# A change to a kernel

A Trainium2 kernel in Tile for eight cores. Each change is traced through the code before it is run; then its result is given, and at the end why.

## The inputs

From the reference program:

~~~python
kernel_name = 'mk_adaln_d1_jaxref_r8_c0fe92'
~~~

The reference program's inputs, by name, type and shape, before any split over the cores:

~~~text
L0_attn_hidden_states: bfloat16 [1, 2048, 512]
L0_attn_W_in: bfloat16 [2048, 512]
L0_attn_conv_w: bfloat16 [1024, 4]
L0_attn_conv_b: bfloat16 [1024]
L0_attn_Wx: bfloat16 [64, 1024]
L0_attn_dt_ln_w: bfloat16 [32]
L0_attn_b_ln_w: bfloat16 [16]
L0_attn_c_ln_w: bfloat16 [16]
L0_attn_Wdt: bfloat16 [1024, 32]
L0_attn_dt_bias: bfloat16 [1024]
L0_attn_A: bfloat16 [1024, 16]
L0_attn_D_param: bfloat16 [1024]
L0_attn_W_out: bfloat16 [512, 1024]
L0_ffn_W: bfloat16 [512, 512]
L0_ffn_b: bfloat16 [512]
L0_ffn_A: bfloat16 [512, 32]
L0_ffn_Bmat: bfloat16 [32, 512]
L0_ffn_LiMEs: bfloat16 [8, 32]
L0_c: bfloat16 [1, 512]
L0_wmod: bfloat16 [512, 3072]
~~~

## The kernel

This version passes the check below.

~~~python
from concourse import mybir
import concourse.bass as bass
from concourse.libnrt import CoreAddress
from concourse.replica_groups import get_dma_mask_from_physical, logical_to_physical_core_id
AF = mybir.ActivationFunctionType
OP = mybir.AluOpType
AX = mybir.AxisListType
ET = mybir.EngineType
BF = mybir.dt.bfloat16
F32 = mybir.dt.float32
H, D, N, R, L = 512, 1024, 16, 32, 2048
NCORE = 8
DC = D // NCORE
CHUNKS = [(0, 256), (256, 768), (1024, 1024)]
BLK = [256, 384, 512]
SHARD = ("core_a", "core_b", "hbm")
def input_shard_spec():
    return {
        "L0_attn_conv_w": (SHARD, None),
        "L0_attn_conv_b": (SHARD,),
        "L0_attn_Wx": (None, SHARD),
        "L0_attn_Wdt": (SHARD, None),
        "L0_attn_dt_bias": (SHARD,),
        "L0_attn_A": (SHARD, None),
        "L0_attn_D_param": (SHARD,),
        "L0_attn_W_out": (SHARD, None),
        "L0_ffn_W": (SHARD, None),
        "L0_ffn_b": (SHARD,),
        "L0_ffn_Bmat": (None, SHARD),
    }
def kernel(tc, ins, outs):
    nc = tc.nc
    G = [list(range(8))]
    x = ins["L0_attn_hidden_states"]
    out = outs[0]
    pid = nc.partition_id()
    from contextlib import ExitStack
    with ExitStack() as es:
        cp = es.enter_context(tc.sbuf_pool(name="const", bufs=1))
        wk = es.enter_context(tc.sbuf_pool(name="work", bufs=2))
        big = es.enter_context(tc.sbuf_pool(name="big", bufs=1))
        rg = es.enter_context(tc.sbuf_pool(name="ring", bufs=3))
        ps = es.enter_context(tc.psum_pool(name="ps", bufs=3))
        psw = es.enter_context(tc.psum_pool(name="psw", bufs=2))
        psx = es.enter_context(tc.psum_pool(name="psx", bufs=1))
        psy = es.enter_context(tc.psum_pool(name="psy", bufs=1))
        es.enter_context(tc.manual_schedule(engines={ET.PE, ET.Activation, ET.DVE, ET.Pool, ET.SP}))
        def row(ap1d):
            return ap1d.unsqueeze(0)
        def col(ap1d):
            return ap1d.unsqueeze(1)
        cpx = es.enter_context(tc.sbuf_pool(name="xch", bufs=1))
        moda = cpx.tile([128, 8, 2], F32, name="moda")
        hfall = big.tile([128, N * 514], BF, name="hfall", tag="hs")
        hf = []
        hf2 = big.tile([128, 4096], BF, name="hf2")
        for c, (base, T) in enumerate(CHUNKS):
            v = hf2[:] if c == 2 else hfall[:, base * 4:(base + T) * 4]
            hf.append(v.rearrange("p (r k a t) -> p r k a t", r=8, k=4, a=2))
        rps = [cpx.tile([64, 8, T // 8], BF, name=f"rp{c}") for c, (b_, T) in enumerate(CHUNKS)]
        bcd = [nc.dram_tensor(f"bcd{c}", [64, 2, 8, T // 16], BF) for c, (b_, T) in enumerate(CHUNKS)]
        dts = [cpx.tile([32, 2, 8, T // 16], BF, name=f"dt{c}") for c, (b_, T) in enumerate(CHUNKS)]
        plA = cpx.tile([128, 8, 512], BF, name="plA")
        plB = cpx.tile([128, 8, 424], BF, name="plB")
        yrs = [cpx.tile([128, 8, 128], BF, name=f"yr{g}") for g in range(2)]
        mr = cpx.tile([128, 8, 2], F32, name="mr")
        dsts = [[moda[:]], [hf[0]], [hf[1]], [hf[2]]]
        for c in range(3):
            dsts += [[rps[c][:]], [bcd[c][:, :, :, :], dts[c][:]]]
        dsts += [[plA[:]], [yrs[0][:]], [yrs[1][:]], [mr[:]], [plB[:]]]
        XMOD, XH, XA, XN, XW, XY, XM = 0, (1, 2, 3), (4, 6, 8), (5, 7, 9), (10, 14), (11, 12), 13
        cm = tc.collective(replica_groups=G, shared_outs=[d for l in dsts for d in l], sems=len(dsts))
        cc = cm.__enter__()
        def xsend(i, *sends):
            inc = 0
            for dst, src, kw in sends:
                inc += cc.remote_dma_broadcast_einops(dst, src, remote_sem=cc.sems[i], **kw)
            cc.wait_inc(cc.sems[i], inc, acquire=dsts[i])
        xt = [cp.tile([128, H], BF, name=f"xt{g}") for g in range(2)]
        own = [(0, 0), (0, 32), (1, 0)]
        for c, (base, T) in enumerate(CHUNKS):
            To = T // NCORE
            g, off = own[c]
            nc.sync.dma_start(out=xt[g][off:off + To, :], in_=x[0, bass.ds(pid * To + base, To), :])
        cT = cp.tile([128, 4], BF, name="cT")
        nc.scalar.dma_start(out=cT[:], in_=ins["L0_c"][0, :].rearrange("(k p) -> p k", p=128))
        wm = ins["L0_wmod"].rearrange("(k p) m -> p k m", p=128)
        wmc = cp.tile([128, 2, 4, 128], BF, name="wmc")
        for j in range(2):
            nc.scalar.dma_start(out=wmc[:, j, :, :], in_=wm[:, :, bass.ds(pid * 128 + 1536 * j, 128)])
        W_in = ins["L0_attn_W_in"]
        wnat = cp.tile([128, 2, H], BF, name="wnat")
        for j in range(2):
            nc.sync.dma_start(out=wnat[:, j, :], in_=W_in[bass.ds(pid * DC + D * j, DC), :])
        identf = cp.tile([128, 128], F32, name="identf")
        nc.gpsimd.memset(identf[:], 1.0)
        nc.gpsimd.affine_select(out=identf[:], in_=identf[:], compare_op=OP.is_equal, fill=0.0,
                                base=0, pattern=[[-1, 128]], channel_multiplier=1)
        ident = cp.tile([128, 128], BF, name="ident")
        nc.vector.tensor_copy(ident[:], identf[:])
        small = cp.tile([128, 4 + 1 + 1 + N], BF, name="small")
        nc.sync.dma_start(out=small[:, 0:4], in_=ins["L0_attn_conv_w"][:, :])
        nc.sync.dma_start(out=small[:, 4:5], in_=col(ins["L0_attn_conv_b"][:]))
        wx = cp.tile([64, DC], BF, name="wx")
        nc.sync.dma_start(out=wx[:], in_=ins["L0_attn_Wx"][:, :])
        nc.sync.dma_start(out=small[:, 5:6], in_=col(ins["L0_attn_D_param"][:]))
        nc.sync.dma_start(out=small[:, 6:6 + N], in_=ins["L0_attn_A"][:, :])
        wdt = cp.tile([128, R], BF, name="wdt")
        nc.sync.dma_start(out=wdt[:], in_=ins["L0_attn_Wdt"][:, :])
        dtb = cp.tile([1, DC], BF, name="dtb")
        nc.sync.dma_start(out=dtb[:], in_=row(ins["L0_attn_dt_bias"][:]))
        lnw = cp.tile([64, 1], BF, name="lnw")
        nc.gpsimd.dma_start(out=lnw[0:32, :], in_=col(ins["L0_attn_dt_ln_w"][:]))
        nc.gpsimd.dma_start(out=lnw[32:48, :], in_=col(ins["L0_attn_b_ln_w"][:]))
        nc.gpsimd.dma_start(out=lnw[48:64, :], in_=col(ins["L0_attn_c_ln_w"][:]))
        mhalf = cp.tile([128, 1], F32, name="mhalf")
        nc.gpsimd.memset(mhalf[:], -0.5)
        blk = cp.tile([64, 64], BF, name="blk")
        nc.gpsimd.memset(blk[:], 1.0 / 16)
        nc.gpsimd.memset(blk[0:32, 0:32], 1.0 / 32)
        nc.gpsimd.memset(blk[0:32, 32:64], 0.0)
        nc.gpsimd.memset(blk[32:64, 0:32], 0.0)
        nc.gpsimd.affine_select(out=blk[32:64, 32:48], in_=blk[32:64, 32:48], compare_op=OP.is_ge, fill=0.0,
                                base=15, pattern=[[0, 16]], channel_multiplier=-1)
        nc.gpsimd.affine_select(out=blk[32:64, 48:64], in_=blk[32:64, 48:64], compare_op=OP.is_ge, fill=0.0,
                                base=-16, pattern=[[0, 16]], channel_multiplier=1)
        def ln_stats(src):
            st = wk.tile([128, 6], F32, name="bnst")
            nc.vector.bn_stats(st[:], src[:])
            mv = wk.tile([128, 2], F32, name="bnmv")
            nc.vector.bn_aggr(mv[:], st[:])
            rs = wk.tile([128, 1], F32, name="bnrs")
            nc.vector.tensor_scalar(rs[:], mv[:, 1:2], 1e-5, None, OP.add)
            nc.gpsimd.tensor_tensor(rs[:], rs[:], mhalf[:, 0:1], OP.pow)
            return mv, rs
        def ln_apply(src, mv, rs, nb=1):
            xn = wk.tile([128, H], BF, name="xn")
            w = H // nb
            for b in range(nb):
                nc.vector.tensor_scalar(xn[:, b * w:(b + 1) * w], src[:, b * w:(b + 1) * w], mv[:, 0:1], rs[:],
                                        OP.subtract, OP.mult)
            return xn
        def transpose4(xn):
            p = ps.tile([128, 4, 128], BF, tag="m", name="ptr")
            for k in range(4):
                nc.tensor.transpose(p[:, k, :], xn[:, k * 128:(k + 1) * 128], ident[:])
            return p
        nc.scalar.preload_act_table_set("silu_and_others")
        ce = cp.tile([128, 4], F32, name="ce")
        nc.scalar.activation(ce[:], cT[:], AF.Silu)
        wo_n = cp.tile([64, D], BF, name="wo_n")
        wf_n = cp.tile([64, H], BF, name="wf_n")
        wmr = cp.tile([128, 4, 2, 64], BF, name="wmr")
        fa = cp.tile([128, 4, R], BF, name="fa")
        bro = cp.tile([1, 64], BF, name="bro")
        bmo = cp.tile([R, 64], BF, name="bmo")
        li = cp.tile([8, R], BF, name="li")
        nc.scalar.dma_start(out=wmr[:, :, 0, :], in_=wm[:, :, bass.ds(pid * 64 + 2 * H, 64)])
        nc.scalar.dma_start(out=wmr[:, :, 1, :], in_=wm[:, :, bass.ds(pid * 64 + 5 * H, 64)])
        nc.scalar.dma_start(out=wo_n[:], in_=ins["L0_attn_W_out"][:, :])
        nc.scalar.dma_start(out=wf_n[:], in_=ins["L0_ffn_W"][:, :])
        nc.scalar.dma_start(out=li[:], in_=ins["L0_ffn_LiMEs"][:, :])
        def tail_loads():
            nc.sync.dma_start(out=fa[:], in_=ins["L0_ffn_A"].rearrange("(k p) d -> p k d", p=128))
            nc.sync.dma_start(out=bro[:], in_=row(ins["L0_ffn_b"][:]))
            nc.sync.dma_start(out=bmo[:], in_=ins["L0_ffn_Bmat"][:, :])
        ones = cp.tile([128, 512], BF, name="ones")
        nc.vector.memset(ones[:], 1.0)
        eps6 = cp.tile([64, 1], F32, name="eps6")
        nc.vector.memset(eps6[:], 1e-6)
        eps5 = cp.tile([128, 1], F32, name="eps5")
        nc.vector.memset(eps5[:], 1e-5)
        upre = big.tile([128, 2, 2 + L // 2], BF, name="upre")
        nc.vector.memset(upre[:, :, 0:2], 0.0)
        S_tiles = [hfall[:, 4096:4096 + N * 130].rearrange("p (n t) -> p n t", n=N), big.tile([128, N, 386], BF, name="S1", tag="Sb")]
        nc.vector.memset(S_tiles[0][:, :, 0:1], 0.0)
        def hf_out(c, p):
            To = CHUNKS[c][1] // NCORE
            off = own[c][1]
            ho = wk.tile([128, 4, 2, To // 2], BF, name=f"ho{c}", bufs=1)
            nc.vector.tensor_copy(ho[:], p[:, :, off:off + To].rearrange("p k (t a) -> p k a t", a=2))
            return ho
        def hf_view(c, k):
            return hf[c][:, :, k, :, :].rearrange("p r a t -> p a r t")
        def h_send(c, ho):
            xsend(XH[c], (hf[c], ho[:], dict(repeat="R p k a t -> S p R k a t")))
        def warm(n):
            pwm = psw.tile([128, 512], F32, name="w")
            for i in range(n):
                nc.tensor.matmul(pwm[:], ident[:], ones[:], start=True, stop=True)
        warm(7)
        st0 = ln_stats(xt[0])
        scv = cp.tile([128, 4], BF, name="scv")
        nc.vector.tensor_copy(scv[:], ce[:])
        st1 = ln_stats(xt[1])
        pmod = ps.tile([128, 2], F32, tag="m", name="pmod")
        for j in range(2):
            for k in range(4):
                nc.tensor.matmul(pmod[:, j:j + 1], wmc[:, j, k, :], scv[:, k:k + 1], start=(k == 0), stop=(k == 3))
        mown = cp.tile([128, 2], F32, name="mown")
        nc.vector.tensor_copy(mown[:], pmod[:])
        xsend(XMOD, (moda[:], mown[:], dict(repeat="R p e -> S p R e")))
        warm(2)
        xn0 = ln_apply(xt[0], *st0)
        p0 = transpose4(xn0)
        ho0 = hf_out(0, p0)
        h_send(0, ho0)
        ho1 = hf_out(1, p0)
        h_send(1, ho1)
        wTr = cp.tile([128, 2, 4, 128], BF, name="wTr")
        def w_in(j, copy):
            p = ps.tile([128, 4, 128], BF, tag="m", name="ptr")
            for k in range(4):
                nc.tensor.transpose(p[:, k, :], wnat[:, j, k * 128:(k + 1) * 128], ident[:])
            copy(wTr[:, j, :, :], p[:])
        w_in(0, nc.scalar.copy)
        xn1 = ln_apply(xt[1], *st1)
        smf = cp.tile([128, 6 + N], F32, name="smf")
        nc.vector.tensor_copy(smf[:], small[:, 0:6 + N])
        ncb = cp.tile([128, 1], F32, name="ncb")
        nc.vector.tensor_scalar(ncb[:], small[:, 4:5], -1.0, None, OP.mult)
        ca1 = cp.tile([128, 4], F32, name="ca1")
        nc.vector.tensor_scalar(ca1[:], moda[:, 4:8, 0], 1.0, None, OP.add)
        wT = cp.tile([128, 2, 4, 128], BF, name="wT")
        for k in range(4):
            nc.vector.tensor_scalar(wT[:, 0, k, :], wTr[:, 0, k, :], ca1[:, k:k + 1], None, OP.mult)
        sab = cp.tile([128, 2, 4], BF, name="sab")
        nc.vector.tensor_copy(sab[:, 0, :], moda[:, 0:4, 0])
        nc.vector.tensor_tensor(sab[:, 1, :], moda[:, 0:4, 0], sab[:, 0, :], OP.subtract)
        bu = cp.tile([128, 2], F32, name="bu")
        def w_bias(j):
            pbu = ps.tile([128, 1], F32, tag="m", name="pbu")
            for i in range(8):
                nc.tensor.matmul(pbu[:], wTr[:, j, i % 4, :], sab[:, i // 4, i % 4:i % 4 + 1],
                                 start=(i == 0), stop=(i == 7))
            nc.vector.tensor_copy(bu[:, j:j + 1], pbu[:])
        p1 = transpose4(xn1)
        pwx = ps.tile([128, 64], BF, tag="m", name="ptr")
        nc.tensor.transpose(pwx[:], wx[:], ident[0:64, 0:64])
        wxT = cp.tile([128, 64], BF, name="wxT")
        nc.scalar.copy(wxT[:], pwx[:])
        ho2 = hf_out(2, p1)
        lnwf = cp.tile([64, 1], F32, name="lnwf")
        nc.vector.tensor_copy(lnwf[:], lnw[:])
        dconv = cp.tile([128, 4, 128], BF, name="dconv")
        for k in range(4):
            nc.gpsimd.tensor_scalar(dconv[:, k, :], identf[:], smf[:, k:k + 1], None, OP.mult)
        h_send(2, ho2)
        Af = smf[:, 6:6 + N]
        dD = cp.tile([128, 128], BF, name="dD")
        nc.gpsimd.tensor_scalar(dD[:], identf[:], smf[:, 5:6], None, OP.mult)
        wdtT = cp.tile([R, DC], BF, name="wdtT")
        us = [big.tile([128, 2, T // 2], BF, name=f"u{c}") for c, (b_, T) in enumerate(CHUNKS)]
        gs_ = [big.tile([128, T], BF, name=f"g{c}") for c, (b_, T) in enumerate(CHUNKS)]
        pps = [big.tile([64, T], BF, name=f"pp{c}", tag=("pp" if c < 1 else f"pp{c}")) for c, (b_, T) in enumerate(CHUNKS)]
        def inproj(c, j, b, pool=None):
            B = BLK[c]
            p = psx.tile([128, B], F32, name="x") if pool is psx else ps.tile([128, B], F32, tag="m", name="pu")
            for k in range(4):
                v = hf_view(c, k)
                if c:
                    v = v[:, b, :, :]
                nc.tensor.matmul(p[:], wT[:, j, k, :], v, start=(k == 0), stop=(k == 3))
            return p
        def u_evict(c, b, p, eng="act"):
            base, T = CHUNKS[c]
            Tp, pb = T // 2, base // 2
            if c == 0:
                dst, src = upre[:, :, 2:2 + Tp], p[:].rearrange("p (a t) -> p a t", a=2)
            else:
                dst, src = upre[:, b, 2 + pb:2 + pb + Tp], p[:]
            if eng == "act":
                nc.scalar.activation(dst, src, AF.Identity, bias=bu[:, 0:1])
            else:
                nc.vector.tensor_scalar(dst, src, bu[:, 0:1], None, OP.add)
        def conv(c, a, pool=None):
            base, T = CHUNKS[c]
            Tp = T // 2
            q = 2 + base // 2
            E, O = upre[:, 0, :], upre[:, 1, :]
            taps = [[(0, O, -2), (1, E, -1), (2, O, -1), (3, E, 0)],
                    [(0, E, -1), (1, O, -1), (2, E, 0), (3, O, 0)]]
            p = psx.tile([128, Tp], F32, name="x") if pool is psx else ps.tile([128, Tp], F32, tag="m", name="pc")
            for i, (k, s, d) in enumerate(taps[a]):
                nc.tensor.matmul(p[:], dconv[:, k, :], s[:, q + d:q + d + Tp], start=(i == 0), stop=(i == 3))
            return p
        def u_silu(c, a, p):
            nc.scalar.activation(us[c][:, a, :], p[:], AF.Silu, bias=smf[:, 4:5])
        ues = {}
        def u_exp(c, a, p):
            ues[a] = wk.tile([128, CHUNKS[c][1] // 2], F32, name="ue", tag="t2k", bufs=3)
            nc.scalar.activation(ues[a][:], p[:], AF.Exp, scale=-1.0, bias=ncb[:])
            nc.vector.tensor_scalar(ues[a][:], ues[a][:], 1e19, None, OP.min)
        def u_ln(a):
            nc.scalar.activation(ues[a][:], ues[a][:], AF.Ln, bias=1.0)
        def u_sig(a):
            nc.scalar.activation(ues[a][:], ues[a][:], AF.Exp, scale=-1.0)
        def u_fin(c, a, p):
            nc.vector.scalar_tensor_tensor(out=us[c][:, a, :], in0=p[:], scalar=smf[:, 4:5], in1=ues[a][:],
                                           op0=OP.add, op1=OP.mult)
        def g_silu(c, b, p):
            B = BLK[c]
            nc.scalar.activation(gs_[c][:, b * B:(b + 1) * B], p[:], AF.Silu, bias=bu[:, 1:2])
        def ssm_mm(c):
            T, B = CHUNKS[c][1], BLK[c]
            uf = us[c][:].rearrange("p a t -> p (a t)")
            pl_ = []
            for b in range(T // B):
                p = ps.tile([64, B], F32, tag="m", name="pss")
                nc.tensor.matmul(p[:], wxT[:], uf[:, b * B:(b + 1) * B], start=True, stop=True)
                pl_.append(p)
            return pl_
        def ssm_copy(c, pl_, eng):
            B = BLK[c]
            for b, p in enumerate(pl_):
                if eng == "act":
                    nc.scalar.copy(pps[c][:, b * B:(b + 1) * B], p[:])
                else:
                    nc.vector.tensor_copy(pps[c][:, b * B:(b + 1) * B], p[:])
        def ssm_partial(c, eng):
            ssm_copy(c, ssm_mm(c), eng)
        def a2a_send(c):
            xsend(XA[c], (rps[c][:].rearrange("p r (a t) -> p r a t", a=2),
                          pps[c][:].rearrange("p (a s t) -> p a s t", a=2, s=8),
                          dict(rearrange="R p a S t -> S p R a t")))
        praws, sqs, pmss, rss, nrms = {}, {}, {}, {}, {}
        def ssm_sum(c):
            To = CHUNKS[c][1] // 8
            praws[c] = ps.tile([64, To], F32, tag="m", name="praw")
            for r in range(8):
                nc.tensor.matmul(praws[c][:], ident[0:64, 0:64], rps[c][:, r, :], start=(r == 0), stop=(r == 7))
        def ssm_raw(c):
            To = CHUNKS[c][1] // 8
            raw = wk.tile([64, To], F32, name=f"raw{c}", bufs=1)
            nc.vector.tensor_copy(raw[:], praws[c][:])
            praws[c] = raw
        def ssm_sq(c):
            sqs[c] = wk.tile([64, CHUNKS[c][1] // 8], BF, name=f"sq{c}", bufs=1)
            nc.scalar.activation(sqs[c][:], praws[c][:], AF.Square)
        def ssm_ms(c):
            To = CHUNKS[c][1] // 8
            pmss[c] = ps.tile([64, To], F32, tag="m", name="pms")
            nc.tensor.matmul(pmss[c][:], blk[:], sqs[c][:], start=True, stop=True)
        def ssm_rs(c):
            rss[c] = wk.tile([64, CHUNKS[c][1] // 8], F32, name=f"rs{c}", bufs=1)
            nc.scalar.activation(rss[c][:], pmss[c][:], AF.Ln, bias=eps6[:])
            nc.scalar.activation(rss[c][:], rss[c][:], AF.Exp, scale=-0.5)
        def ssm_nrm(c):
            nrms[c] = wk.tile([64, CHUNKS[c][1] // 8], BF, name=f"nrm{c}", bufs=1)
            nc.vector.scalar_tensor_tensor(out=nrms[c][:], in0=praws[c][:], scalar=lnwf[:], in1=rss[c][:],
                                           op0=OP.mult, op1=OP.mult)
        def ag_send(c):
            nv = nrms[c][:].rearrange("p (a t) -> p a t", a=2)
            kw = dict(repeat="R p a t -> S p a R t")
            xsend(XN[c], (bcd[c][:, :, :, :], nv, kw), (dts[c][:], nv[0:32], kw))
        deltas, dus, dss = {}, {}, {}
        def alloc_delta(c):
            T = CHUNKS[c][1]
            deltas[c] = big.tile([128, T], F32, name="delta", bufs=2)
            dus[c] = big.tile([128, T], BF, name="du", bufs=2)
            dss[c] = big.tile([128, T // 2], F32, name="dsum", bufs=2)
        zp_ = {}
        def dt_proj(c, b):
            B = BLK[c]
            dtf = dts[c][:].rearrange("p a r t -> p (a r t)")
            p = ps.tile([128, B], F32, tag="m", name="pz")
            nc.tensor.matmul(p[:], dtb[:], ones[0:1, 0:B], start=True, stop=False)
            nc.tensor.matmul(p[:], wdtT[:], dtf[:, b * B:(b + 1) * B], start=False, stop=True)
            zp_[c, b] = [p, None]
        def softplus(c, *blocks):
            for b in blocks:
                zp_[c, b][1] = wk.tile([128, BLK[c]], F32, name="spt", tag="t2k", bufs=3)
                nc.scalar.activation(zp_[c, b][1][:], zp_[c, b][0][:], AF.Abs)
            for b in blocks:
                t = zp_[c, b][1]
                nc.scalar.activation(t[:], t[:], AF.Exp, scale=-1.0)
            for b in blocks:
                t = zp_[c, b][1]
                nc.scalar.activation(t[:], t[:], AF.Ln, bias=1.0)
        def mk_delta(c, b):
            p, t = zp_[c, b]
            sl = slice(b * BLK[c], (b + 1) * BLK[c])
            nc.vector.scalar_tensor_tensor(out=deltas[c][:, sl], in0=p[:], scalar=0.0, in1=t[:],
                                           op0=OP.max, op1=OP.add)
        def mk_du(c, b, eng):
            sl = slice(b * BLK[c], (b + 1) * BLK[c])
            eng.tensor_tensor(dus[c][:, sl], deltas[c][:, sl], us[c][:].rearrange("p a t -> p (a t)")[:, sl], OP.mult)
        def mk_ds(c):
            T = CHUNKS[c][1]
            nc.gpsimd.tensor_tensor(dss[c][:], deltas[c][:, 0:T // 2], deltas[c][:, T // 2:T], OP.add)
        steps = []
        for c, (base, T) in enumerate(CHUNKS):
            w = 1024 // T
            for n in range(0, N, w):
                steps.append((c, n, w))
        NS = len(steps)
        first = [0, 4, 20]
        bt_, ct_, aeos, Ps, bs, ws, qs, qcs, scs = {}, {}, {}, {}, {}, {}, {}, {}, {}
        btct = {}
        def load_row(s, r0, nm, bufs):
            c, n, w = steps[s]
            T = CHUNKS[c][1]
            t = rg.tile([128, w, T], BF, name=nm, bufs=bufs)
            nc.sync.dma_start(out=t[:], in_=bass.AP(bcd[c], (r0 + n) * T, [[0, 128], [T, w], [1, T]]))
            return t
        def A_b(s):
            bt_[s] = load_row(s, 32, "Bt", 4)
        def A_c(s):
            ct_[s] = load_row(s, 48, "Ct", 6)
        def A_bc(c):
            T = CHUNKS[c][1]
            bt = wk.tile([16, T // 2], BF, name="bt16", bufs=1)
            ct = wk.tile([16, T // 2], BF, name="ct16", bufs=1)
            nc.sync.dma_start(out=bt[:], in_=bass.AP(bcd[c], 32 * T, [[T, 16], [1, T // 2]]))
            nc.sync.dma_start(out=ct[:], in_=bass.AP(bcd[c], 48 * T, [[T, 16], [1, T // 2]]))
            btct[c] = (bt, ct)
        def B_exp(s):
            c, n, w = steps[s]
            T = CHUNKS[c][1]
            aeos[s] = rg.tile([128, w, T], BF, name="aeo", bufs=5)
            Ps[s] = rg.tile([128, w, T // 2], F32, name="P", bufs=4)
            for i in range(w):
                nc.scalar.activation(aeos[s][:, i, :], deltas[c][:], AF.Exp, scale=Af[:, n + i:n + i + 1])
            for i in range(w):
                nc.scalar.activation(Ps[s][:, i, :], dss[c][:], AF.Exp, scale=Af[:, n + i:n + i + 1])
        def C_b(s):
            c, n, w = steps[s]
            T = CHUNKS[c][1]
            bs[s] = rg.tile([128, w, T], BF, name="b", bufs=3)
            nc.vector.tensor_tensor(bs[s][:], dus[c][:].unsqueeze(1).to_broadcast([128, w, T]), bt_[s][:],
                                    OP.mult)
        def C_w(s):
            c, n, w = steps[s]
            T = CHUNKS[c][1]
            Tp = T // 2
            w2 = rg.tile([128, w, Tp], BF, name="w2", bufs=2)
            nc.vector.tensor_tensor(w2[:], aeos[s][:, :, Tp:T], bs[s][:, :, 0:Tp], OP.mult)
            ws[s] = psw.tile([128, w, Tp], F32, name="w")
            nc.tensor.matmul(ws[s][:], ident[:], bs[s][:, :, Tp:T], start=True, stop=False)
            nc.tensor.matmul(ws[s][:], ident[:], w2[:], start=False, stop=True)
        Sc = {}
        def D_scan(s):
            c, n, w = steps[s]
            Tp = CHUNKS[c][1] // 2
            if s in first:
                if c < 2:
                    Sc[c] = S_tiles[c]
                else:
                    Sc[c] = big.tile([128, N, 514], BF, name="S2", tag="hs")
                if c:
                    ppT = CHUNKS[c - 1][1] // 2
                    nc.vector.tensor_copy(Sc[c][:, :, 0:1], Sc[c - 1][:, :, ppT:ppT + 1])
            S = Sc[c]
            for i in range(w):
                nc.vector.tensor_tensor_scan(S[:, n + i, 1:Tp + 1], Ps[s][:, i, :], ws[s][:, i, :], S[:, n + i, 0:1],
                                             OP.mult, OP.add)
        def E_q(s):
            c, n, w = steps[s]
            Tp = CHUNKS[c][1] // 2
            qs[s] = rg.tile([128, w, Tp], BF, name="q", bufs=4)
            nc.vector.tensor_tensor(qs[s][:], aeos[s][:, :, 0:Tp], Sc[c][:, n:n + w, 0:Tp], OP.mult)
        def F_sc(s, eng):
            c, n, w = steps[s]
            T = CHUNKS[c][1]
            Tp = T // 2
            scs[s] = rg.tile([128, w, Tp], BF, name="sc", bufs=4)
            eng.tensor_tensor(scs[s][:], Sc[c][:, n:n + w, 1:Tp + 1], ct_[s][:, :, Tp:T], OP.mult)
        def F_qc(s, eng):
            c, n, w = steps[s]
            Tp = CHUNKS[c][1] // 2
            qcs[s] = rg.tile([128, w, Tp], BF, name="qc", bufs=4)
            eng.tensor_tensor(qcs[s][:], qs[s][:], ct_[s][:, :, 0:Tp], OP.mult)
        ys = {}
        dcbs = {}
        def cb_pre(c):
            Tp = CHUNKS[c][1] // 2
            bt, ct = btct[c]
            cb = wk.tile([16, Tp], BF, name="cb16", bufs=1)
            nc.vector.tensor_tensor(cb[:], bt[:], ct[:], OP.mult)
            pcb = ps.tile([128, Tp], F32, tag="m", name="pcb")
            nc.tensor.matmul(pcb[:], ones[0:16, 0:128], cb[:], start=True, stop=True)
            dcbs[c] = pcb
        def cb_post(c):
            Tp = CHUNKS[c][1] // 2
            dcb = wk.tile([128, Tp], BF, name="dcb", bufs=1)
            nc.vector.tensor_tensor(dcb[:], dcbs[c][:], dus[c][:, 0:Tp], OP.mult)
            dcbs[c] = dcb
        def y_init(c):
            Tp = CHUNKS[c][1] // 2
            ys[c] = [psy.tile([128, Tp], F32, name=f"y{a}") for a in range(2)]
            for a in range(2):
                nc.tensor.matmul(ys[c][a][:], dD[:], us[c][:, a, :], start=True, stop=False)
            nc.tensor.matmul(ys[c][0][:], ident[:], dcbs[c][:], start=False, stop=False)
        def G_y(s):
            c, n, w = steps[s]
            for a, t in ((1, scs[s]), (0, qcs[s])):
                for i in range(w):
                    nc.tensor.matmul(ys[c][a][:], ident[:], t[:, i, :], start=False, stop=(n + i == N - 1))
        y2 = [big.tile([128, 1024], BF, name=f"y2_{g}", tag=f"y2_{g}") for g in range(2)]
        def y_out(c):
            base, T = CHUNKS[c]
            Tp = T // 2
            g, o = (0, base) if c < 2 else (1, 0)
            for a in ((0, 1) if c < 2 else (1, 0)):
                nc.vector.tensor_tensor(y2[g][:, o:o + T].rearrange("p (t a) -> p a t", a=2)[:, a, :], ys[c][a][:],
                                        gs_[c][:, a * Tp:(a + 1) * Tp], OP.mult)
        tw = {}
        pl = cp.tile([128, 936], BF, name="pl")
        nc.gpsimd.memset(pl[:, 800:936], 0.0)
        wk_bm = cp.tile([R, 64], F32, name="bmh")
        def w_gate1(h):
            if h == 0:
                tw["slo"] = cp.tile([128, 4], F32, name="slo")
                nc.vector.tensor_tensor(tw["slo"][:], ce[:], scv[:], OP.subtract)
                tw["srep"] = wk.tile([128, 8, 128], BF, name="srep", tag="t2k", bufs=3)
            v = (ce, tw["slo"])[h]
            for k in range(4):
                nc.vector.tensor_scalar(tw["srep"][:, 4 * h + k, :], ones[:, 0:128], v[:, k:k + 1], None, OP.mult)
        def w_gate2():
            p = psw.tile([128, 2, 64], F32, tag="w", name="pg")
            for k in range(8):
                nc.tensor.matmul(p[:], tw["srep"][:, k, :], wmr[:, k % 4, :, :], start=(k == 0), stop=(k == 7))
            tw["pg"] = p
        def w_gate3():
            p = tw["pg"]
            pgs = wk.tile([128, 2, 64], F32, name="pgs", bufs=1)
            nc.vector.tensor_copy(pgs[:], p[:])
            sg = wk.tile([128, 2, 64], F32, name="gsg", bufs=1)
            nc.vector.tensor_scalar(sg[:], pgs[:], 0.0, 2.0, OP.is_ge, OP.mult)
            mag = wk.tile([128, 2, 64], F32, name="gmag", bufs=1)
            nc.vector.scalar_tensor_tensor(out=mag[:], in0=pgs[:], scalar=-1.0, in1=pgs[:], op0=OP.mult, op1=OP.max)
            nc.vector.tensor_scalar(mag[:], mag[:], 0.25, None, OP.max)
            go = wk.tile([128, 2, 64], F32, name="go", bufs=1)
            nc.vector.scalar_tensor_tensor(out=go[:], in0=sg[:], scalar=-1.0, in1=mag[:], op0=OP.add, op1=OP.mult)
            tw["go"] = go
            tw["cb"] = cp.tile([128, 4], F32, name="cb1")
            nc.vector.tensor_scalar(tw["cb"][:], moda[:, 4:8, 1], 1.0, None, OP.add)
        def w_trans1():
            p = psw.tile([128, 8, 64], BF, tag="w", name="ptr")
            for k in range(8):
                nc.tensor.transpose(p[:, k, :], wo_n[:, k * 128:(k + 1) * 128], ident[0:64, 0:64])
            tw["p1"] = p
        def w_evict1():
            nc.vector.tensor_tensor(pl[:, 0:512].rearrange("p (k o) -> p k o", k=8), tw["p1"][:],
                                    tw["go"][:, 0:1, :].to_broadcast([128, 8, 64]), OP.mult)
        def w_trans2():
            p = psx.tile([128, 5, 64], BF, tag="x", name="ptr")
            for k in range(4):
                nc.tensor.transpose(p[:, k, :], wf_n[:, k * 128:(k + 1) * 128], ident[0:64, 0:64])
            nc.tensor.transpose(p[0:R, 4, 0:8], li[:], ident[0:8, 0:8])
            tw["p2"] = p
        def w_evict2():
            go, p = tw["go"], tw["p2"]
            nc.vector.tensor_tensor(pl[:, 512:768].rearrange("p (k o) -> p k o", k=4), p[:, 0:4, :],
                                    go[:, 1:2, :].to_broadcast([128, 4, 64]), OP.mult)
            nc.vector.tensor_copy(pl[:, 768:800].rearrange("p (k o) -> p k o", k=4), p[:, 0:4, 0:8])
            tw["liT"] = cp.tile([R, 8], BF, name="liT")
            nc.vector.tensor_copy(tw["liT"][:], p[0:R, 4, 0:8])
        def w_evict3():
            go = tw["go"]
            nc.gpsimd.tensor_tensor(pl[0:1, 800:864], bro[:], go[0:1, 1, :], OP.mult)
            nc.gpsimd.tensor_scalar(wk_bm[:], bmo[:], 0.5, None, OP.mult)
            nc.gpsimd.tensor_tensor(pl[0:R, 864:928], wk_bm[:], go[0:R, 1, :], OP.mult)
            nc.gpsimd.tensor_copy(pl[0:1, 928:936], bro[:, 0:8])
        def w_send(i):
            if i == 0:
                xsend(XW[0], (plA[:], pl[:, 0:512], dict(repeat="R p f -> S p R f")))
            else:
                xsend(XW[1], (plB[:], pl[:, 512:936], dict(repeat="R p f -> S p R f")))
        woT = plA[:].rearrange("p r (k o) -> p k r o", k=8)
        wfT = plB[:, :, 0:256].rearrange("p r (k o) -> p k r o", k=4)
        wf8 = plB[:, 0, 256:288].rearrange("p (k o) -> p k o", k=4)
        brow = plB[0:1, :, 288:352]
        bms = plB[0:R, :, 352:416]
        brow8 = plB[0:1, 0, 416:424]
        x1s = [cp.tile([128, H], F32, name=f"x1_{g}") for g in range(2)]
        zts = [cp.tile([R, 128], BF, name=f"zt_{g}") for g in range(2)]
        mx = cp.tile([128, 2], F32, name="mx")
        hsl = cp.tile([128, 16], F32, name="hsl")
        tt = [{}, {}]
        def t_send(g):
            kw = dict(rearrange="R p S t -> S p R t")
            if g == 0:
                xsend(XY[0], (yrs[0][:, :, 0:32], y2[0][:, 0:256].rearrange("p (s t) -> p s t", s=8), kw),
                      (yrs[0][:, :, 32:128], y2[0][:, 256:1024].rearrange("p (s t) -> p s t", s=8), kw))
            else:
                xsend(XY[1], (yrs[1][:], y2[1][:].rearrange("p (s t) -> p s t", s=8), kw))
        def t_oproj(g, lo, hi):
            if lo == 0:
                tt[g]["X"] = (psx if g == 0 else psw).tile([128, 512], F32, name=("x" if g == 0 else "w"))
                nc.tensor.matmul(tt[g]["X"][:], ident[:], xt[g][:], start=True, stop=False)
            for r in range(lo, hi):
                nc.tensor.matmul(tt[g]["X"][:], yrs[g][:, r, :], woT[:, r, :, :], start=False, stop=(r == 7))
        def t_ln1(g):
            X = tt[g]["X"]
            st = wk.tile([128, 6], F32, name="bnst")
            nc.vector.bn_stats(st[:], X[:])
            mv = wk.tile([128, 2], F32, name="bnmv")
            nc.vector.bn_aggr(mv[:], st[:])
            rs = wk.tile([128, 1], F32, name="bnrs")
            nc.scalar.activation(rs[:], mv[:, 1:2], AF.Ln, bias=eps5[:])
            nc.scalar.activation(rs[:], rs[:], AF.Exp, scale=-0.5)
            tt[g]["st"] = (mv, rs)
        def t_ln2(g):
            xn = ln_apply(tt[g]["X"], *tt[g]["st"], nb=2)
            pt = []
            for h in range(2):
                p = ps.tile([128, 2, 128], BF, tag="m", name="ptr")
                for k in range(2):
                    nc.tensor.transpose(p[:, k, :], xn[:, (2 * h + k) * 128:(2 * h + k + 1) * 128], ident[:])
                pt += [p[:, 0, :], p[:, 1, :]]
            tt[g]["pt"] = pt
        def t_mod(g):
            pt = tt[g]["pt"]
            hT = [wk.tile([128, 128], BF, name=f"hT{g}_{k}", bufs=1) for k in range(4)]
            for k in range(4):
                if g == 0 or k < 2:
                    nc.scalar.activation(hT[k][:], pt[k], AF.Identity, scale=tw["cb"][:, k:k + 1],
                                         bias=moda[:, k, 1:2])
                else:
                    nc.vector.tensor_scalar(hT[k][:], pt[k], tw["cb"][:, k:k + 1], moda[:, k, 1:2],
                                            OP.mult, OP.add)
            tt[g]["hT"] = hT
            nc.scalar.copy(x1s[g][:], tt[g]["X"][:])
        def t_z(g):
            hT = tt[g]["hT"]
            pz = ps.tile([R, 128], F32, tag="m", name="pzt")
            for k in range(4):
                nc.tensor.matmul(pz[:], fa[:, k, :], hT[k][:], start=(k == 0), stop=(k == 3))
            pa = ps.tile([64, 16], F32, tag="m", name="pa")
            for k in range(4):
                nc.tensor.matmul(pa[:, 0:8], hT[k][:].rearrange("p (t a) -> p a t", a=2)[:, 1, :],
                                 wf8[:, k, :], start=(k == 0), stop=False)
            nc.tensor.matmul(pa[:, 0:8], ones[0:1, 0:64], brow8, start=False, stop=True)
            tt[g]["pa"] = pa
            nc.scalar.copy(zts[g][:], pz[:])
        def t_anchor(g):
            pa = tt[g]["pa"]
            nc.tensor.matmul(pa[:, 8:16], zts[g][:].rearrange("p (t a) -> p a t", a=2)[:, 1, :], tw["liT"][:],
                             start=True, stop=True)
            nc.vector.tensor_reduce(mx[64 * g:64 * g + 64, :], pa[:].rearrange("p (s e) -> p s e", s=2), axis=AX.X,
                                    op=OP.max, apply_absolute_value=True)
            nc.vector.tensor_copy(hsl[64 * g:64 * g + 64, :], pa[:])
        def t_h(g, lo=0, hi=5):
            hT = tt[g]["hT"]
            if lo == 0:
                tt[g]["F"] = (psx if g == 0 else psw).tile([128, 512], F32, name=("x" if g == 0 else "w"))
            for k in range(lo, min(hi, 4)):
                nc.tensor.matmul(tt[g]["F"][:], hT[k][:], wfT[:, k, :, :], start=(k == 0), stop=False)
            if hi == 5:
                nc.tensor.matmul(tt[g]["F"][:], ones[0:1, 0:128], brow, start=False, stop=False)
        p = inproj(0, 0, 0)
        w_bias(0)
        u_evict(0, 0, p)
        w_in(1, nc.vector.tensor_copy)
        for k in range(4):
            nc.vector.tensor_scalar(wT[:, 1, k, :], wTr[:, 1, k, :], ca1[:, k:k + 1], None, OP.mult)
        pc = [conv(0, a) for a in range(2)]
        for a in range(2):
            u_silu(0, a, pc[a])
        w_bias(1)
        p = inproj(0, 1, 0, psx)
        g_silu(0, 0, p)
        nc.scalar.preload_act_table_set("natural_log_exp_and_others")
        w_gate1(0)
        ssm_partial(0, "dve")
        a2a_send(0)
        w_gate1(1)
        for b in range(2):
            u_evict(1, b, inproj(1, 0, b), "dve")
        ssm_sum(0)
        ssm_sq(0)
        ssm_ms(0)
        ssm_rs(0)
        ssm_nrm(0)
        ag_send(0)
        pc = [conv(1, a, (psx, None)[a]) for a in range(2)]
        for a in range(2):
            u_exp(1, a, pc[a])
        pwd = ps.tile([R, DC], BF, tag="m", name="ptr")
        nc.tensor.transpose(pwd[:], wdt[:], ident[:])
        nc.vector.tensor_copy(wdtT[:], pwd[:])
        w_gate2()
        for a in range(2):
            u_ln(a)
        w_trans1()
        w_gate3()
        A_b(0)
        A_c(0)
        A_b(1)
        A_bc(0)
        for s in range(1, 4):
            A_c(s)
            if s < 3:
                A_b(s + 1)
        tail_loads()
        alloc_delta(0)
        dt_proj(0, 0)
        softplus(0, 0)
        for a in range(2):
            u_sig(a)
        w_evict1()
        pu2 = [inproj(2, 0, 0)]
        mk_delta(0, 0)
        mk_ds(0)
        mk_du(0, 0, nc.vector)
        B_exp(0)
        C_b(0)
        for a in range(2):
            u_fin(1, a, pc[a])
        p = ssm_mm(1)
        C_w(0)
        ssm_copy(1, p, "dve")
        a2a_send(1)
        C_b(1)
        B_exp(1)
        B_exp(2)
        bg = {s: [] for s in range(NS + 3)}
        def at(s, f, *a):
            bg[s].append(lambda: f(*a))
        held = {}
        def hold(key, f, *a):
            held[key] = f(*a)
        at(0, ssm_sum, 1)
        at(0, ssm_sq, 1)
        at(0, ssm_ms, 1)
        at(0, ssm_rs, 1)
        def norm1():
            ssm_nrm(1)
            ag_send(1)
            for f, i in ((A_b, 4), (A_bc, 1), (A_c, 4), (A_b, 5)):
                f(i)
        def delta1():
            for b in range(2):
                mk_delta(1, b)
            mk_ds(1)
            for b in range(2):
                mk_du(1, b, nc.vector)
        at(1, norm1)
        at(3, delta1)
        at(1, alloc_delta, 1)
        for b in range(2):
            at(1, dt_proj, 1, b)
        at(1, softplus, 1, 0, 1)
        at(0, lambda: u_evict(2, 0, pu2[0], "dve"))
        at(0, lambda: pu2.append(inproj(2, 0, 1)))
        at(1, lambda: u_evict(2, 1, pu2[1], "dve"))
        for a in range(2):
            at(4, lambda a=a: hold(("c", a), conv, 2, a))
        for b in range(2):
            at(5, lambda b=b: hold(("g", b), inproj, 1, 1, b, (psx, ps)[b]))
        def visit():
            nc.scalar.preload_act_table_set("silu_and_others")
            for a in range(2):
                u_silu(2, a, held["c", a])
            for b in range(2):
                g_silu(1, b, held["g", b])
            nc.scalar.preload_act_table_set("natural_log_exp_and_others")
        at(6, visit)
        at(7, ssm_partial, 2, "act")
        at(8, a2a_send, 2)
        at(10, ssm_sum, 2)
        at(10, ssm_sq, 2)
        at(10, ssm_ms, 2)
        at(11, ssm_rs, 2)
        at(12, ssm_nrm, 2)
        at(12, ag_send, 2)
        at(15, alloc_delta, 2)
        for b in range(2):
            at(15, dt_proj, 2, b)
            at(15 + b, softplus, 2, b)
            at(16 + b, mk_delta, 2, b)
        at(17, mk_ds, 2)
        for b in range(2):
            at(17, mk_du, 2, b, (nc.vector, nc.gpsimd)[b])
        at(8, w_trans2)
        at(9, w_evict2)
        at(10, w_evict3)
        at(9, w_send, 0)
        at(18, w_send, 1)
        def last_gates():
            nc.scalar.preload_act_table_set("silu_and_others")
            for b in range(2):
                g_silu(2, b, inproj(2, 1, b))
            nc.scalar.preload_act_table_set("natural_log_exp_and_others")
        at(33, last_gates)
        for c in range(3):
            s0 = first[c]
            at(s0, cb_pre, c)
            at(s0 + 1, cb_post, c)
            if c:
                at(s0 + 2, y_out, c - 1)
            at(s0 + 2, y_init, c)
        at(23, t_send, 0)
        at(25, t_oproj, 0, 0, 4)
        at(26, t_oproj, 0, 4, 8)
        at(27, t_ln1, 0)
        at(28, t_ln2, 0)
        at(29, t_mod, 0)
        at(30, t_z, 0)
        at(31, t_anchor, 0)
        at(31, t_h, 0)
        for s in range(NS):
            if 2 <= s < NS - 4:
                A_b(s + 4)
            if 2 <= s < NS - 3:
                A_c(s + 3)
            if s and s + 4 in first:
                A_bc(steps[s + 4][0])
            D_scan(s)
            if s == NS - 1:
                F_sc(s, nc.gpsimd)
                E_q(s)
                F_qc(s, nc.vector)
                E_q(s - 1)
                F_qc(s - 1, nc.vector)
                G_y(s - 2)
                break
            if s == 0:
                C_w(1)
            if s == 3:
                E_q(s)
            for f in bg[s]:
                f()
            for i in {1: [], 2: [], 3: [4, 5, 6]}.get(s, [s + 3]):
                if i < NS:
                    B_exp(i)
            if s == 3:
                C_b(4)
                C_w(4)
                C_b(5)
                C_w(5)
            else:
                if s != 2 and s < NS - 2:
                    C_b(s + 2)
                if s < NS - 2:
                    E_q(s)
                if s != 2 and s < NS - 2:
                    C_w(s + 2)
            F_sc(s, nc.gpsimd)
            if s < NS - 2:
                F_qc(s, nc.gpsimd)
            if s >= 2:
                G_y(s - 2)
        G_y(NS - 2)
        G_y(NS - 1)
        y_out(2)
        t_send(1)
        warm(4)
        t_oproj(1, 0, 8)
        t_ln1(1)
        t_ln2(1)
        t_mod(1)
        t_z(1)
        t_anchor(1)
        xsend(XM, (mr[:], mx[:], dict(repeat="R p e -> S p R e")))
        cm.__exit__(None, None, None)
        of = big.tile([128, 2, 8, H], BF, name="of", tag="hs")
        co = tc.collective(replica_groups=G, shared_outs=[of[:]], sems=4)
        cc2 = co.__enter__()
        onesf = cp.tile([2, 128], F32, name="onesf")
        nc.gpsimd.memset(onesf[:], 1.0)
        t_h(1, 0, 2)
        gm = wk.tile([128, 2], F32, name="gm")
        nc.vector.tensor_reduce(gm[:], mr[:].rearrange("p r e -> p e r"), axis=AX.X, op=OP.max)
        pm = ps.tile([2, 128], F32, tag="m", name="pm")
        nc.tensor.transpose(pm[:], gm[:], identf[:])
        t_h(1, 2, 4)
        m1 = wk.tile([2, 1], F32, name="m1")
        nc.vector.tensor_reduce(m1[:], pm[:], axis=AX.X, op=OP.max)
        md = wk.tile([2, 2], F32, name="md")
        nc.vector.tensor_scalar(md[:], identf[0:2, 0:2], m1[:], None, OP.mult)
        pb = ps.tile([128, 2], F32, tag="m", name="pb")
        nc.tensor.matmul(pb[:], onesf[:], md[:], start=True, stop=True)
        t_h(1, 4, 5)
        warm(6)
        ng = wk.tile([128, 2], F32, name="ng")
        nc.vector.tensor_scalar(ng[:], pb[:], 1e-6, -2.0, OP.max, OP.mult)
        nc.vector.reciprocal(ng[:], ng[:])
        lg = wk.tile([128, 8], F32, name="lg")
        nc.vector.tensor_scalar(lg[:], hsl[:, 0:8], ng[:, 0:1], None, OP.mult)
        nc.vector.scalar_tensor_tensor(out=lg[:], in0=hsl[:, 8:16], scalar=ng[:, 1:2], in1=lg[:],
                                       op0=OP.mult, op1=OP.add)
        nmx = wk.tile([128, 1], F32, name="nmx")
        nc.vector.tensor_reduce(nmx[:], lg[:], axis=AX.X, op=OP.min)
        pe = wk.tile([128, 8], F32, name="pe")
        se = wk.tile([128, 1], F32, name="se")
        nc.scalar.activation(pe[:], lg[:], AF.Exp, bias=nmx[:], scale=-1.0, accum_out=se[:])
        srt = wk.tile([128, 8], F32, name="srt")
        nc.vector.max(srt[:], pe[:])
        rse = wk.tile([128, 1], F32, name="rse")
        nc.vector.reciprocal(rse[:], se[:])
        pd_ = wk.tile([128, 8], F32, name="pd_")
        nc.vector.tensor_scalar(pd_[:], pe[:], srt[:, 1:2], rse[:], OP.subtract, OP.mult)
        mk = wk.tile([128, 8], F32, name="mk")
        nc.scalar.activation(mk[:], pd_[:], AF.Exp, scale=-2.0)
        nc.vector.tensor_scalar(mk[:], mk[:], 1.0, None, OP.add)
        nc.vector.reciprocal(mk[:], mk[:])
        sw = wk.tile([128, 1], F32, name="sw")
        nc.vector.scalar_tensor_tensor(out=pe[:], in0=pe[:], scalar=1.0, in1=mk[:], op0=OP.mult, op1=OP.mult,
                                       accum_out=sw[:])
        nc.vector.scalar_tensor_tensor(out=sw[:], in0=se[:], scalar=1e-9, in1=sw[:], op0=OP.mult, op1=OP.add)
        nc.vector.reciprocal(sw[:], sw[:])
        wt = wk.tile([128, 8], BF, name="wt")
        nc.vector.tensor_scalar(wt[:], pe[:], sw[:], None, OP.mult)
        pw = ps.tile([8, 128], BF, tag="m", name="pw")
        nc.tensor.transpose(pw[:], wt[:], ident[:])
        wT8 = wk.tile([8, 128], BF, name="wT8")
        nc.vector.tensor_copy(wT8[:], pw[:])
        pmx = ps.tile([R, 128], F32, tag="m", name="pmx")
        nc.tensor.matmul(pmx[:], li[:], wT8[:], start=True, stop=True)
        ob = [wk.tile([128, H], BF, name=f"ob{g}", bufs=1) for g in range(2)]
        zps = []
        for g in range(2):
            zp = wk.tile([R, 64, 2], BF, name=f"zp{g}", bufs=1)
            nc.vector.tensor_tensor(zp[:], zts[g][:].rearrange("p (t a) -> p t a", a=2),
                                    pmx[:, 64 * g:64 * g + 64].unsqueeze(2).to_broadcast([R, 64, 2]), OP.mult)
            nc.tensor.matmul(tt[g]["F"][:], zp[:].rearrange("p t a -> p (t a)"), bms, start=False, stop=True)
        for g in range(2):
            nc.vector.tensor_tensor(ob[g][:], tt[g]["F"][:], x1s[g][:], OP.add)
        def store(g, ranks, src):
            for c, (base, T) in enumerate(CHUNKS):
                To = T // NCORE
                gc, off = own[c]
                if gc != g:
                    continue
                dst = out[0, base:base + T, :].rearrange("(r t) h -> t r h", r=8)
                eng = nc.sync if off == 0 else nc.scalar
                eng.dma_start(out=dst[:, ranks[0]:ranks[1], :], in_=src[off:off + To])
        for arm in tc.SwitchCoreId([ET.Pool, ET.SP, ET.Activation]):
            rank = arm.logical % 8
            phys = [logical_to_physical_core_id(arm.logical - rank + r, arm.node_id_4) for r in range(8)]
            if rank:
                to = CoreAddress.from_physical(phys[0])
                for g in range(2):
                    cc2.remote_dma(of[:, g, rank, :], ob[g][:], remote_sem=cc2.sems[2 * g + rank // 4], pid=to.pnc,
                                   routing_id=to.rid, dma_engine_mask=get_dma_mask_from_physical(phys[rank], phys[0]))
            else:
                cc2.wait_entry_barrier(synchronizes=[of[:]])
                for g in range(2):
                    store(g, (0, 1), ob[g][:].unsqueeze(1))
                for g, (lo, hi) in ((0, (1, 4)), (1, (1, 4)), (0, (4, 8)), (1, (4, 8))):
                    n = sum(get_dma_mask_from_physical(phys[r], phys[0]).bit_count() for r in range(lo, hi))
                    cc2.wait_inc(cc2.sems[2 * g + lo // 4], n, acquire=[of[:, g, lo:hi, :]])
                    store(g, (lo, hi), of[:, g, lo:hi, :])
        co.__exit__(None, None, None)
~~~

## The check

Each version is built for the chip and then run in the instruction-level simulator with its race detector on. The run must end, and the outputs must be finite and agree with the reference within bounds. A version can fail by a data race, a semaphore race, a deadlock, NaN or inf, wrong values, a read of memory that it has not written, or a refusal by the build. The simulator fills memory that was never written with NaN and refuses most reads of bytes that still belong to an earlier tile. Tile gives a tile its slot at its first write; tiles of one tag take their slots in the order in which the code first writes them, while other ready work may be reordered; a deadlock over slots is found when the kernel is built.

## Change 1, to the kernel above

~~~diff
--- before.py
+++ after.py
@@ -423,11 +423,11 @@
                 nc.scalar.activation(aeos[s][:, i, :], deltas[c][:], AF.Exp, scale=Af[:, n + i:n + i + 1])
             for i in range(w):
                 nc.scalar.activation(Ps[s][:, i, :], dss[c][:], AF.Exp, scale=Af[:, n + i:n + i + 1])
-        def C_b(s):
+        def C_b(s, eng=nc.vector):
             c, n, w = steps[s]
             T = CHUNKS[c][1]
             bs[s] = rg.tile([128, w, T], BF, name="b", bufs=3)
-            nc.vector.tensor_tensor(bs[s][:], dus[c][:].unsqueeze(1).to_broadcast([128, w, T]), bt_[s][:],
+            eng.tensor_tensor(bs[s][:], dus[c][:].unsqueeze(1).to_broadcast([128, w, T]), bt_[s][:],
                                     OP.mult)
         def C_w(s):
             c, n, w = steps[s]
@@ -700,19 +700,18 @@
         for a in range(2):
             u_sig(a)
         w_evict1()
-        pu2 = [inproj(2, 0, 0)]
         mk_delta(0, 0)
         mk_ds(0)
         mk_du(0, 0, nc.vector)
         B_exp(0)
         C_b(0)
+        C_b(1, nc.gpsimd)
         for a in range(2):
             u_fin(1, a, pc[a])
         p = ssm_mm(1)
         C_w(0)
         ssm_copy(1, p, "dve")
         a2a_send(1)
-        C_b(1)
         B_exp(1)
         B_exp(2)
         bg = {s: [] for s in range(NS + 3)}
@@ -736,19 +735,18 @@
             mk_ds(1)
             for b in range(2):
                 mk_du(1, b, nc.vector)
-        at(1, norm1)
         at(3, delta1)
-        at(1, alloc_delta, 1)
+        at(2, alloc_delta, 1)
         for b in range(2):
-            at(1, dt_proj, 1, b)
-        at(1, softplus, 1, 0, 1)
-        at(0, lambda: u_evict(2, 0, pu2[0], "dve"))
-        at(0, lambda: pu2.append(inproj(2, 0, 1)))
-        at(1, lambda: u_evict(2, 1, pu2[1], "dve"))
+            at(2, dt_proj, 1, b)
+        at(2, softplus, 1, 0, 1)
+        for b in range(2):
+            at(2 + b, lambda b=b: hold(("u", b), inproj, 2, 0, b))
+            at(4, lambda b=b: u_evict(2, b, held["u", b]))
         for a in range(2):
-            at(4, lambda a=a: hold(("c", a), conv, 2, a))
+            at(5, lambda a=a: hold(("c", a), conv, 2, a))
         for b in range(2):
-            at(5, lambda b=b: hold(("g", b), inproj, 1, 1, b, (psx, ps)[b]))
+            at(6, lambda b=b: hold(("g", b), inproj, 1, 1, b, (psx, ps)[b]))
         def visit():
             nc.scalar.preload_act_table_set("silu_and_others")
             for a in range(2):
@@ -756,8 +754,8 @@
             for b in range(2):
                 g_silu(1, b, held["g", b])
             nc.scalar.preload_act_table_set("natural_log_exp_and_others")
-        at(6, visit)
-        at(7, ssm_partial, 2, "act")
+        at(7, visit)
+        at(8, ssm_partial, 2, "act")
         at(8, a2a_send, 2)
         at(10, ssm_sum, 2)
         at(10, ssm_sq, 2)
@@ -765,9 +763,9 @@
         at(11, ssm_rs, 2)
         at(12, ssm_nrm, 2)
         at(12, ag_send, 2)
-        at(15, alloc_delta, 2)
+        at(14, alloc_delta, 2)
         for b in range(2):
-            at(15, dt_proj, 2, b)
+            at(14, dt_proj, 2, b)
             at(15 + b, softplus, 2, b)
             at(16 + b, mk_delta, 2, b)
         at(17, mk_ds, 2)
@@ -786,7 +784,7 @@
         at(33, last_gates)
         for c in range(3):
             s0 = first[c]
-            at(s0, cb_pre, c)
+            bg[s0].insert(0, lambda c=c: cb_pre(c))
             at(s0 + 1, cb_post, c)
             if c:
                 at(s0 + 2, y_out, c - 1)
@@ -835,6 +833,8 @@
                     C_b(s + 2)
                 if s < NS - 2:
                     E_q(s)
+                if s == 1:
+                    norm1()
                 if s != 2 and s < NS - 2:
                     C_w(s + 2)
             F_sc(s, nc.gpsimd)
~~~

### Trace

1. Hunks in order.
 - `C_b` gains `eng=nc.vector`; it writes `bs[s]` (tag `b`, 3 slots) and reads `dus`, `bt_`.
 - Prologue: `inproj(2, 0, 0)` goes (one `ps` tag `m` bank); `C_b(1)` moves ahead of `u_fin` and onto Pool.
 - `norm1` leaves `bg[1]`; `alloc_delta(1)`, `dt_proj(1, b)` and `softplus(1, 0, 1)` move from 1 to 2.
 - The chunk-2 `u` projections go to 2 and 3 through `held["u", b]`, their evictions to 4, `conv` to 5, the gate projections to 6.
 - `visit` moves to 7, `ssm_partial(2)` to 8, `alloc_delta(2)` and `dt_proj(2, b)` to 14.
 - `cb_pre(c)` goes to the front of `bg[first[c]]`.
 - `norm1()` runs at s=1 between `E_q(1)` and `C_w(3)`.

2. The steps are needed as numbers. `w = 1024 // T` gives 4, 1, 1, so chunk 0 is s=0..3, chunk 1 is 4..19, chunk 2 is 20..35, NS=36. This matches `first = [0, 4, 20]`. The listed engines follow written order, so a wait on a later instruction of the same queue would be a deadlock.

3. Is `C_b(1, nc.gpsimd)` legal? Output `bs[1]`, input `dus[0]` (broadcast along a free dimension with step 0) and `bt_[1]` are all SBUF bf16 with 128 partitions from 0. The Trainium skill forbids PSUM to GpSimd; nothing here is PSUM. Each Q7 core works on its own 16 partitions, and no operand crosses partitions. It also says the shared SBUF port makes one side block, which costs time only. Legal.

4. Who writes those inputs first? `mk_du(0, 0, nc.vector)` writes all 256 columns of `dus[0]` (one block, BLK 256) earlier in the text; `A_b(1)` loads `bt_[1]` earlier. Both are tile dependencies, so the change of engine brings a semaphore. Readers of `bs[1]` are `C_w(1)` at s=0 on DVE and PE, later in the text. The Pool instruction needs nothing after it: tag `b` takes slot 2 of 3 fresh. Next users: `bs[2]` at s=0 takes slot 3, `bs[3]` at s=1 takes `bs[0]`'s slot, whose readers are in `C_w(0)`; `bs[4]` at s=3 follows `C_w(1)`. No cycle.

5. Does Pool hold up a send that Pool's own input needs? `C_b(1)` precedes `a2a_send(1)`; its inputs come from exchange 0, finished by `ag_send(0)` earlier. Every core has the same order, so no core waits on a later send of another. Send order stays XA1, XN1, XA2, XW0.

6. Bt ring, 4 slots: tiles 0..3 are loaded in the prologue. `norm1` issues `A_b(4)` (slot of 0, read by `C_b(0)`) and `A_b(5)` (slot of 1, read now by Pool in the prologue). At s=2 `A_b(6)` needs `C_b(2)`, issued at s=0; at s=3 `A_b(7)` needs `C_b(3)`, issued at s=1. `norm1` is called before the top of s=2, so first writes stay in order 4, 5, 6. Ct, 6 slots: 0..3, then 4 in `norm1`, 5 at s=2, 6 at s=3 in the slot of 0, whose readers `F_sc(0)` and `F_qc(0)` are issued at s=0. Orders hold.

7. `A_bc(1)` in `norm1` reuses `bt16` and `ct16` (bufs=1). The reader of the old ones is `cb_pre(0)`, now first in `bg[0]`, so it precedes. `A_bc(2)` at s=16 follows `cb_pre(1)` at s=4. `btct[1]` exists by s=4. Closed.

8. Does tag `m` with 3 banks survive? Prologue: `pc[1]` and `pz` are held when `mk_delta(0, 0)` frees `pz`; `u_fin` frees `pc[1]`; `ssm_mm(1)` takes two, freed by `ssm_copy`. One fewer than before.
 - s=0: `pcb` (a), `praw` (b), `pms` (c); `ssm_rs(1)` frees c.
 - s=1: `cb_post(0)` frees a, `ssm_nrm(1)` in `norm1` frees b.
 - s=2: `pz` a and b, `pu` for u0 in c. Full, with every release they need already issued.
 - s=3: `delta1` is appended before the u1 projection; its `mk_delta` pair frees a and b; u1 takes a.

9. s=4: `cb_pre(1)` is at the front, ahead of both evictions. Are all three banks taken then? Held are u0 (c) and u1 (a); b is free from `mk_delta(1, 1)`. `pcb` takes b, then both evictions free c and a. s=5: two `conv` tiles take c and a; `cb_post(1)`, last there, frees b. s=6: the gate projection with `ps` takes b; the other uses `psx`, whose last tile `pc[0]` was freed by `u_fin(1, 0)`. s=7: `visit` reads all four. s=8: `ssm_partial(2)` takes two and Act empties them; `w_trans2` takes `psx` after `visit` freed it. No cycle at the tightest points.

10. Later: s=10 `praw` and `pms`, freed at 12 and 11. s=14 the two `pz`, freed at 16 and 17. `cb_pre(2)` at 20 finds all free. `dt_proj(2)` reads `dts[2]`, whose `ag_send(2)` with `acquire=dsts[i]` is at 12, before 14.

11. Tag `t2k`, 3 slots: `srep`, `ue`, `ue`, then `spt` for chunk 0 in `srep`'s slot after `w_gate2`. At s=2 the chunk-1 pair follows `u_fin` and `mk_delta(0, 0)`, so slots are free. For chunk 2, the `spt` tiles at 15 and 16 follow `delta1`. Tag `delta`, 2 slots: `deltas[2]` is first written at 16 in the slot of chunk 0, last read by `B_exp(3)` at s=0. The dictionary entries are made at 2 and 14, before `delta1` and `mk_delta(2)`.

12. Values: `B_exp(4)` at s=3 runs after `bg[3]`, so `deltas[1]` and `dss[1]` are complete. `conv(2, a)` at s=5 reads `upre` columns from both `u_evict(2, b)` calls at s=4, plus the two columns before them, from chunk 1. `dcbs[0]` is made at 1 and read by `y_init(0)` at 2; chunk 1 at 5 and 6. `ssm_partial(2)` at 8 reads `us[2]` from `visit` at 7 and is appended before `a2a_send`. `gs_[1]` from 7 is read at 22. `hfall` is still in place for `inproj(1, 1, b)` at 6: `S2` takes tag `hs` only at s=20. The region for `S_tiles[0]` starts at column 4096, where `hf[1]` ends.

13. Python binding: `lambda b=b` and `lambda c=c` bind at once; `held` is filled at 2 and 3 before use at 4, and `nc` exists when the default of `eng` is evaluated. `psw` keeps its order: `C_w(3)` after `norm1` still follows `D_scan(1)`, which frees `ws[1]`.

14. No fault has been met. The riskiest new access is `pcb` of `cb_pre(1)` at s=4 while both chunk-2 `u` tiles are unread; `delta1` at s=3, freeing both `pz` banks before u1 takes one, closes it. The forecast is that the run ends with the same values.

Verdict before the run: it passes the check (chance of passing: 90 in 100).

### Result

The version passed the check.

## Why change 1 passed

A near version read memory that it had not written, or went out of bounds:

~~~text
concourse.bass_interp.WorkerFailure: Worker process crashed during simulation: 1 (exit code 1), 3 (exit code 1), 4 (exit code 1), 5 (exit code 1), 7 (exit code 1), 8 (exit code 1)
Worker 1 raised RuntimeError: Attempt to read data for sbuf tensor dt1_137 (id: 13) accessed memory that's uninitialized
(The other workers' errors are in this exception's `raised`, and on stderr.)
~~~

From that version to this one:

~~~diff
--- before.py
+++ after.py
@@ -737,8 +737,8 @@
                 mk_du(1, b, nc.vector)
         at(3, delta1)
-        at(1, alloc_delta, 1)
+        at(2, alloc_delta, 1)
         for b in range(2):
-            at(1, dt_proj, 1, b)
-        at(1, softplus, 1, 0, 1)
+            at(2, dt_proj, 1, b)
+        at(2, softplus, 1, 0, 1)
         for b in range(2):
             at(2 + b, lambda b=b: hold(("u", b), inproj, 2, 0, b))
~~~

The place that the near version shows to break is the read of `dts[1]`. The change takes `at(1, norm1)` out of `bg[1]` and calls `norm1()` in the loop body at s=1, after `bg[1]` has run. `norm1` holds `ag_send(1)`, whose `xsend` fills `dts[1]` and declares the count with `cc.wait_inc(cc.sems[i], inc, acquire=dsts[i])`. That declaration holds no engine. It makes this core's reads and writes of the acquired buffers that are written after it wait, not those written before it.

`dt_proj(1, b)` reads `dts[1]` in its second matmul, so it must be written after `norm1()`. `at(2, dt_proj, 1, b)` puts it in `bg[2]`, one trip later, and keeps it right.

The near version kept `at(1, dt_proj, 1, b)`. Both matmuls then stood in `bg[1]`, before the send and before the acquire, so nothing made the second one wait for the exchange, and the run stopped on `dt1_137` being "uninitialized". The message names the tensor, not the instruction; the diff between the two versions moves only `alloc_delta(1)`, `dt_proj(1, b)` and `softplus(1, 0, 1)`, and of these `dt_proj` alone reads `dts[1]`.

In the kernel before the change `at(1, norm1)` was appended to `bg[1]` ahead of `dt_proj`. The rule on acquire is a settled fact of the tools; the order is from the code.

The trace in hindsight. The forecast was right. The deciding order is left unsaid for chunk 1: step 8 has `norm1` at s=1 and the two `pz` at s=2, but only as bank counts. Step 10 makes the needed check for `dts[2]` alone ("`ag_send(2)` with `acquire=dsts[i]` is at 12, before 14"). Step 14 names `pcb` at s=4 as the riskiest access, while the near version shows `dts[1]` to be an access that fails once its reader stays at 1. The pass is consistent, in the simulator, with the slot and bank counts of steps 6, 8, 9 and 11; it says nothing of the chip.

To carry over. When a send with its acquire is moved later inside a software-pipelined loop, check for every chunk that each read of the received buffer is written after the `wait_inc`, since reads written before it do not wait.
